# A change to a kernel

A Trainium2 kernel in Tile. Each change is traced through the code before it is run; then its result is given, and at the end why.

## The inputs

From the reference program:

~~~python
kernel_name = 'mk_conv_attn_hybrid_d2_conv_nhwc384_2615e8'
~~~

The reference program's inputs, by name, type and shape:

~~~text
x: float32 [4, 32, 32, 384]
L0_conv_w_q: float32 [384, 384]
L0_conv_b_q: float32 [384]
L0_conv_w_off0: float32 [3, 3, 64, 384]
L0_conv_b_off0: float32 [384]
L0_conv_ln_g: float32 [384]
L0_conv_ln_b: float32 [384]
L0_conv_w_offp: float32 [64, 2]
L0_conv_w_k: float32 [384, 384]
L0_conv_b_k: float32 [384]
L0_conv_w_v: float32 [384, 384]
L0_conv_b_v: float32 [384]
L0_conv_w_out: float32 [384, 384]
L0_conv_b_out: float32 [384]
L0_conv_rpe: float32 [63, 63, 6]
L1_attn_qkv_w: float32 [384, 1152]
L1_attn_qkv_b: float32 [1152]
L1_attn_proj_w: float32 [384, 384]
L1_attn_proj_b: float32 [384]
L1_attn_lambda_k1: float32 [12, 32]
L1_attn_lambda_v1: float32 [12, 32]
L1_attn_lambda_k2: float32 [12, 32]
L1_attn_lambda_v2: float32 [12, 32]
L1_ffn_gate_w: float32 [384, 4]
L1_ffn_gate_b: float32 [4]
L1_ffn_w1: float32 [4, 384, 1536]
L1_ffn_b1: float32 [4, 1536]
L1_ffn_w2: float32 [4, 1536, 384]
L1_ffn_b2: float32 [4, 384]
~~~

## The kernel

This version passes the check below. Parts that the changes do not touch are left out, as marked.

~~~python
import math
from contextlib import ExitStack
import numpy as np
import concourse.bass as bass
import concourse.tile as tile
from concourse import mybir
from concourse.masks import make_identity
from concourse._compat import with_exitstack
F32 = mybir.dt.float32
I32 = mybir.dt.int32
AF = mybir.ActivationFunctionType
ALU = mybir.AluOpType
AX = mybir.AxisListType
PSUM = bass.MemoryType.PSUM
DRAM = bass.MemoryType.DRAM
P = 128
B, HI, WI, NC = 4, 32, 32, 384
N = HI * WI
NB = N // P
CK = NC // P
G, GC = 6, 64
WP = WI + 2
NPIX = (HI + 1) * WP
R_IN = 25
U_LO = 46
U_N = 96
F_N = 64
WIN = 33
WROWS = 17
# ... lines 30 to 35 stand in the diff
    return bass.AP(ap.tensor, ap.offset, dims)
@with_exitstack
def body(
    ctx: ExitStack,
    tc: tile.TileContext,
    x, w_q, b_q, w_off0, b_off0, ln_g, ln_b, w_offp, w_k, b_k, w_v, b_v, w_out, b_out, rpe,
    qkv_w, qkv_b, proj_w, proj_b, lam_k1, lam_v1, lam_k2, lam_v2,
    gate_w, gate_b, w1, b1, w2, b2,
    c_ref, c_base, c_up, c_gauss,
    out,
):
    nc = tc.nc
    ctx.enter_context(nc.allow_non_contiguous_dma(reason="images and small vectors"))
    dram = ctx.enter_context(tc.tile_pool(name="dram", bufs=1, space=DRAM))
    const = ctx.enter_context(tc.tile_pool(name="const", bufs=1))
    xpool = ctx.enter_context(tc.tile_pool(name="x", bufs=1))
    xs_in = x.rearrange("b h w c -> b (h w) c")
    xb = []
    for b in range(B):
        t = xpool.tile([P, NB, NC], F32, tag=f"x{b}", name=f"x{b}")
        nc.sync.dma_start(t, xs_in[b].rearrange("(k p) c -> p k c", p=P))
        xb.append(t)
    ident = const.tile([P, P], F32, tag="ident", name="ident")
    make_identity(nc, ident)
    ones = const.tile([P, P], F32, tag="ones", name="ones")
    nc.vector.memset(ones, 1.0)
    BK, BO, BQ, B1 = CK, 2 * CK, 3 * CK, 4 * CK
    NROW = B1 + E_N * HC
    cols = const.tile([P, NROW], F32, tag="cols", name="cols")
    bw = [const.tile([P, NB, G, 4], F32, tag=f"bw{b}", name=f"bw{b}") for b in range(B)]
    widx = [const.tile([P, NB, G, 2], I32, tag=f"widx{b}", name=f"widx{b}") for b in range(B)]
    q_d = [dram.tile([CK, P, N], F32, tag=f"q_d{b}", name=f"q_d{b}") for b in range(B)]
    k_d = [dram.tile([CK, P, N], F32, tag=f"k_d{b}", name=f"k_d{b}") for b in range(B)]
# ... lines 69 to 74 stand in the diff
        a = pool.tile(shape, F32, tag="rs_a", name=f"{name}_a")
        nc.vector.tensor_scalar(a, var, eps, None, ALU.add)
        r = pool.tile(shape, F32, tag="rs_r", name=f"{name}_r")
        nc.scalar.activation(r, a, AF.Sqrt)
        nc.vector.reciprocal(r, r)
        t = pool.tile(shape, F32, tag="rs_t", name=f"{name}_t")
        nc.vector.tensor_tensor(t, r, r, ALU.mult)
        nc.vector.tensor_tensor(t, t, a, ALU.mult)
        nc.vector.tensor_scalar(t, t, -0.5, 1.5, ALU.mult, ALU.add)
        nc.vector.tensor_tensor(r, r, t, ALU.mult)
        return r
    with tc.tile_pool(name="a_w", bufs=1) as aw, tc.tile_pool(name="a_1", bufs=1) as a1, tc.tile_pool(
        name="a_2", bufs=2
    ) as a2, tc.tile_pool(name="a_s", bufs=2) as asm, tc.tile_pool(
        name="a_mm", bufs=3, space=PSUM
    ) as pmm, tc.tile_pool(name="a_tr", bufs=2, space=PSUM) as ptr, tc.tile_pool(
        name="a_st", bufs=2, space=PSUM
    ) as pst:
        rows = aw.tile([NROW, P], F32, tag="rows", name="rows")
        for at, src, n in (
            (0, b_q, CK),
            (BK, b_k, CK),
            (BO, b_off0, CK),
            (BQ, qkv_b[0:NC], CK),
        ):
            nc.scalar.dma_start(rows[at : at + n, :], src.rearrange("(a p) -> a p", p=P))
        nc.scalar.dma_start(rows[B1:NROW, :], b1.rearrange("e (a p) -> (e a) p", p=P))
# ... lines 102 to 107 stand in the diff
        nc.gpsimd.memset(wc, 0.0)
        w_taps = w_off0.rearrange("i j c d -> c (i j) d")
        for g in range(G):
            r0 = (g % 2) * GC
            nc.sync.dma_start(
                wc[r0 : r0 + GC, :, g // 2, r0 : r0 + GC], w_taps[:, :, g * GC : (g + 1) * GC]
# ... lines 114 to 119 left out
        row_bcast(lng, ln_g)
        lnb = aw.tile([P, NC], F32, tag="lnb", name="lnb")
        row_bcast(lnb, ln_b)
        bv = aw.tile([P, NC], F32, tag="bv", name="bv")
        row_bcast(bv, b_v)
        wp = aw.tile([P, GC, 2], F32, tag="wp", name="wp")
        row_bcast(wp.rearrange("p c t -> p (c t)"), w_offp.rearrange("c t -> (c t)"))
        ref = aw.tile([P, NB, 2], F32, tag="ref", name="ref")
        nc.scalar.dma_start(ref, c_ref)
        base = aw.tile([P, 2, G], F32, tag="base", name="base")
        nc.scalar.dma_start(base, c_base)
# ... lines 131 to 143 left out
        nc.vector.tensor_scalar(uh, u1, 0.5, None, ALU.mult)
# ... lines 145 to 150 left out
        nc.vector.tensor_tensor(
            uv[:, :, K0 + 1 :, 1], uh[:, :, 0 : R_IN - 1], uh[:, :, 1:R_IN], ALU.add
        )
        tv = table.rearrange("(h f u) j -> h u f j", h=G, f=F_N)
        for h in range(G):
            row = u2[:, h, :]
            nc.gpsimd.dma_start(
                tv[h], bass.AP(row.tensor, row.offset, [list(row.ap[0]), [1, F_N], [1, WIN]])
# ... lines 159 to 163 left out
        for b in range(B):
            iv = image(b)
            for e in range(2):
                edge = 0 if e == 0 else HI
                nc.gpsimd.dma_start(iv[:, edge, :, e, :], bc(zero[:, :], 1, WP))
                y0 = 1 - e
                for side in (0, WP - 1):
                    nc.gpsimd.dma_start(iv[:, y0 : y0 + HI, side, e, :], bc(zero[:, :], 1, HI))
        def transposed(dst, src, name):
            for c in range(CK):
                pt = ptr.tile([P, 512], F32, tag="tr", name=f"pt_{name}_{c}")
                for k in range(4):
                    nc.tensor.transpose(
                        pt[:, k * P : (k + 1) * P], src[:, k, c * P : (c + 1) * P], ident
                    )
                if c % 2:
                    nc.scalar.copy(dst[:, c, :], pt)
                else:
                    nc.vector.tensor_copy(dst[:, c, :], pt)
        def front(b):
            xt = xb[b]
            inv = 1.0 / (N * (NC // 32))
            def group_mean(src, name):
                ps = pst.tile([P, 512], F32, tag="st", name=f"ps_{name}")
                for k in range(NB):
                    nc.tensor.matmul(
                        ps[:, :NC], ones, src(k), start=(k == 0), stop=(k == NB - 1)
                    )
                m = asm.tile([P, 32], F32, tag="gm", name=name)
                nc.vector.tensor_reduce(
                    m, ps[:, :NC].rearrange("p (g c) -> p g c", c=12), AX.X, ALU.add
                )
                nc.vector.tensor_scalar(m, m, inv, None, ALU.mult)
# ... lines 197 to 199 left out
            def of_group(m):
                return bc(bc(m[:, :], 1, NB), 3, 12)
# ... lines 202 to 204 left out
            nc.vector.tensor_tensor(by_group(xn), by_group(xt), of_group(m), ALU.subtract)
            sq = []
            for f in range(2):
                t = a2.tile([P, NB // 2, NC], F32, tag="half", bufs=1, name=f"sq{b}_{f}")
                nc.scalar.activation(t, xn[:, 4 * f : 4 * f + 4, :], AF.Square)
                sq.append(t)
            yield
            va = group_mean(lambda k: sq[k // 4][:, k % 4, :], f"gvar{b}")
            r = rstd_of(asm, va, 1e-5, [P, 32], f"grstd{b}")
            nc.vector.tensor_tensor(by_group(xn), by_group(xn), of_group(r), ALU.mult)
            yield
            xnT = a1.tile([P, CK, N], F32, tag="T", name=f"xnT{b}")
# ... lines 217 to 221 left out
            for c in range(CK):
                for f in range(2):
# ... lines 224 to 232 left out
                    nc.scalar.activation(
# ... lines 234 to 236 left out
                        bias=cols[:, c : c + 1],
                    )
                    qt = a2.tile([P, 512], F32, tag="kt", name=f"qt{b}_{c}_{f}")
                    nc.vector.tensor_scalar(qt, ps, cols[:, c : c + 1], None, ALU.add)
# ... lines 241 to 251 left out
            oT = a1.tile([P, CK, N], F32, tag="T", name=f"oT{b}")
            for c in range(CK):
                for f in range(2):
                    ps = pmm.tile([P, 512], F32, tag="mm", name=f"pso{b}_{c}_{f}")
                    for t in range(9):
                        dy, dx = divmod(t, 3)
# ... lines 258 to 264 left out
                    nc.scalar.activation(
# ... lines 266 to 268 left out
                        bias=cols[:, BO + c : BO + c + 1],
# ... lines 270 to 272 left out
            mv = asm.tile([P, NB, 2], F32, tag="mv", name=f"omv{b}")
            for k in range(NB):
                pt = ptr.tile([P, 512], F32, tag="tr", name=f"pt_o{b}_{k}")
# ... lines 276 to 280 left out
                st = asm.tile([P, 6], F32, tag="bn", name=f"obn{b}_{k}")
# ... lines 282 to 284 left out
        def tail(b):
            o, mv = normed[b]
# ... lines 287 to 296 left out
            for t in range(2):
                for f in range(2):
                    blocks = slice(4 * f, 4 * f + 4)
# ... lines 300 to 312 left out
            nc.vector.tensor_scalar(pos, off, HI / 2.0, None, ALU.mult)
            nc.vector.tensor_tensor(pos, pos, bc(ref[:, :, :], 2, G), ALU.add)
            def floor(dst, src, name):
                i = asm.tile([P, NB, G, 2], I32, tag="fl_i", name=f"{name}_i")
                nc.vector.tensor_copy(i, src)
                nc.vector.tensor_copy(dst, i)
                gt = asm.tile([P, NB, G, 2], F32, tag="fl_g", name=f"{name}_g")
                nc.vector.tensor_tensor(gt, dst, src, ALU.is_gt)
                nc.vector.tensor_tensor(dst, dst, gt, ALU.subtract)
            w = asm.tile([P, NB, G, 2], F32, tag="w", name=f"w{b}")
            nc.vector.tensor_scalar(w, pos, 0.5, None, ALU.add)
            fl = asm.tile([P, NB, G, 2], F32, tag="fl", name=f"fl{b}")
            floor(fl, w, f"fl{b}")
            nc.vector.tensor_scalar(fl, fl, 0.0, float(WP - 2), ALU.max, ALU.min)
            nc.vector.tensor_tensor(w, w, fl, ALU.subtract)
            nc.vector.tensor_scalar(w, w, 0.0, 1.0, ALU.max, ALU.min)
            ad = asm.tile([P, NB, G], F32, tag="ad", name=f"ad{b}")
            nc.vector.scalar_tensor_tensor(
                ad, fl[:, :, :, 1], float(WP), fl[:, :, :, 0], ALU.mult, ALU.add
            )
            nc.vector.tensor_tensor(ad, ad, bc(base[:, 0, :], 1, NB), ALU.add)
            pidx = asm.tile([P, NB, G], I32, tag="pidx", name=f"pidx{b}")
            nc.vector.tensor_copy(pidx, ad)
            s = asm.tile([P, NB, G, 2], F32, tag="s", name=f"s{b}")
            nc.vector.tensor_scalar(s, pos, -1.0, 1.0, ALU.mult, ALU.add)
            nc.vector.tensor_scalar(s, s, float(-U_LO), float(F_N - 1 - U_LO), ALU.max, ALU.min)
            fs = asm.tile([P, NB, G, 2], F32, tag="fs", name=f"fs{b}")
            floor(fs, s, f"fs{b}")
            nc.vector.tensor_tensor(s, s, fs, ALU.subtract)
            for t, at in ((1, 0), (0, 2)):
                nc.vector.tensor_scalar(bw[b][:, :, :, at], s[:, :, :, t], -1.0, 1.0, ALU.mult, ALU.add)
                nc.vector.tensor_copy(bw[b][:, :, :, at + 1], s[:, :, :, t])
            nc.vector.scalar_tensor_tensor(
                ad, fs[:, :, :, 0], float(U_N), fs[:, :, :, 1], ALU.mult, ALU.add
            )
            nc.vector.tensor_tensor(ad, ad, bc(base[:, 1, :], 1, NB), ALU.add)
            nc.vector.tensor_copy(widx[b][:, :, :, 0], ad)
            nc.vector.tensor_scalar(widx[b][:, :, :, 1], ad, 16.0, None, ALU.add)
            img_b = img[b][:, :]
            for f in range(2):
                xs = a2.tile([P, NB // 2, NC], F32, tag="xs", name=f"xs{b}_{f}")
                for k4 in range(4):
                    k = 4 * f + k4
                    ga = a2.tile([P, G, 2, 2 * GC], F32, tag="ga", name=f"ga{b}_{k}")
                    for g in range(G):
                        nc.gpsimd.indirect_dma_start(
                            out=ga[:, g].rearrange("p s c -> p (s c)"),
                            out_offset=None,
                            in_=img_b,
                            in_offset=bass.IndirectOffsetOnAxis(ap=pidx[:, k, g : g + 1], axis=0),
                        )
                    d = a2.tile([P, G, 2 * GC], F32, tag="d", name=f"d{b}_{k}")
                    nc.vector.tensor_tensor(d, ga[:, :, 1, :], ga[:, :, 0, :], ALU.subtract)
                    nc.vector.tensor_tensor(d, d, bc(w[:, k, :, 0], 2, 2 * GC), ALU.mult)
                    nc.vector.tensor_tensor(d, d, ga[:, :, 0, :], ALU.add)
                    xk = xs[:, k4, :].rearrange("p (g c) -> p g c", c=GC)
                    nc.vector.tensor_tensor(xk, d[:, :, GC:], d[:, :, :GC], ALU.subtract)
                    nc.vector.tensor_tensor(xk, xk, bc(w[:, k, :, 1], 2, GC), ALU.mult)
                    nc.vector.tensor_tensor(xk, xk, d[:, :, :GC], ALU.add)
# ... lines 372 to 374 left out
                for c in range(CK):
# ... lines 376 to 385 left out
                    nc.vector.tensor_scalar(
                        kt, ps, cols[:, BK + c : BK + c + 1], GC**-0.5, ALU.add, ALU.mult
                    )
                    nc.sync.dma_start(k_d[b][c][:, f * 512 : (f + 1) * 512], kt)
                for k4 in range(4):
# ... lines 391 to 401 left out
                    nc.vector.tensor_tensor(vt, ps[:, :NC], bv, ALU.add)
# ... lines 403 to 405 left out
        for b in range(B + 1):
            ahead = front(b) if b < B else iter(())
            behind = tail(b - 1) if b > 0 else iter(())
            left = True
            while left:
                left = False
                for part in (ahead, ahead, behind):
                    left = next(part, part) is not part or left
    cw_ctx = ExitStack()
    cw = cw_ctx.enter_context(tc.tile_pool(name="c_w", bufs=1))
# ... lines 416 to 420 left out
    row_bcast(bkv, qkv_b[NC : 3 * NC])
    bproj = cw.tile([P, NC], F32, tag="bproj", name="bproj")
    row_bcast(bproj, proj_b)
    gm = cw.tile([P, CK, P], F32, tag="gm", name="gm")
    nc.scalar.dma_start(gm, bc(c_gauss, 1, CK))
    lam = []
    for n, (lk, lv) in enumerate(((lam_k1, lam_v1), (lam_k2, lam_v2))):
        lt = []
        for src in (lk, lv):
            t = cw.tile([P, CK, D1], F32, tag=f"lam{len(lt)}", name=f"lam{n}_{len(lt)}")
            for c in range(CK):
                nc.scalar.dma_start(t[:, c, :], bc(src[4 * c : 4 * c + 4, :], 1, D1))
            lt.append(t)
        nc.vector.tensor_tensor(lt[0], lt[0], lt[1], ALU.mult)
        s = cw.tile([P, CK], F32, tag=f"lams{n}", name=f"lams{n}")
        nc.vector.tensor_reduce(s, lt[0], AX.X, ALU.add)
        nc.scalar.activation(s, s, AF.Exp)
        lam.append(s)
    lf = cw.tile([P, CK], F32, tag="lf", name="lf")
    nc.vector.tensor_tensor(lf, lam[0], lam[1], ALU.subtract)
    lam_init = 0.8 - 0.6 * math.exp(-0.3 * (2 - 1))
    nc.vector.tensor_scalar(lf, lf, lam_init, None, ALU.add)
    nc.vector.tensor_scalar(lf, lf, -1.0, 1.0, ALU.mult, ALU.add)
    nc.vector.tensor_tensor(gm, gm, bc(lf[:, :], 2, P), ALU.mult)
    with tc.tile_pool(name="b_w", bufs=1) as bwp, tc.tile_pool(name="b_qkv", bufs=2) as bq, tc.tile_pool(
        name="b_win", bufs=6
    ) as bwin, tc.tile_pool(name="b_t", bufs=2) as bt, tc.tile_pool(
        name="b_bias", bufs=16
    ) as bbias, tc.tile_pool(name="b_e", bufs=2) as be, tc.tile_pool(
        name="b_at", bufs=1
    ) as bat, tc.tile_pool(name="b_s", bufs=3) as bs, tc.tile_pool(
        name="b_ps", bufs=2, space=PSUM
    ) as bps, tc.tile_pool(name="b_pt", bufs=2, space=PSUM) as bpt, tc.tile_pool(
        name="b_po", bufs=1, space=PSUM
    ) as bpo:
        wo = bwp.tile([P, CK, NC], F32, tag="wo", name="wo")
        nc.scalar.dma_start(wo, w_out.rearrange("(a p) d -> p a d", p=P))
        bo = bwp.tile([P, NC], F32, tag="bo", name="bo")
        row_bcast(bo, b_out)
        table_ap = table[:, :]
        units = [(b, h, f) for b in range(B) for h in range(G) for f in range(2)]
        pairs = {}
        biases = {}
        ao = {}
        attn = {}
        def load(b, c):
            q = bq.tile([P, N], F32, tag="q", name=f"q{b}_{c}")
            nc.sync.dma_start(q, q_d[b][c])
            k = bq.tile([P, N], F32, tag="k", name=f"k{b}_{c}")
# ... lines 470 to 475 left out
        def bias(u, nb):
            b, h, f = u
            win = bwin.tile([P, WROWS * WIN], F32, tag="win", name=f"win{b}_{h}_{f}_{nb}")
            nc.gpsimd.indirect_dma_start(
                out=win,
                out_offset=None,
                in_=table_ap,
                in_offset=bass.IndirectOffsetOnAxis(ap=widx[b][:, nb, h, f : f + 1], axis=0),
# ... lines 484 to 488 left out
            nc.vector.scalar_tensor_tensor(tf, win[:, WIN:], wt[1], tf, ALU.mult, ALU.add)
            o = bbias.tile([P, 16, WI], F32, tag="bias", name=f"bias{b}_{h}_{f}_{nb}")
            nc.scalar.activation(o, t[:, :, 0:WI], AF.Copy, scale=wt[2])
            nc.vector.scalar_tensor_tensor(o, t[:, :, 1:WIN], wt[3], o, ALU.mult, ALU.add)
            biases[u, nb] = o.rearrange("p y x -> p (y x)")
        def scores(u, mb):
# ... lines 495 to 498 left out
            ps = bps.tile([P, N], F32, tag="s", name=f"s{b}_{h}_{f}_{mb}")
            for n in range(2):
# ... lines 501 to 507 left out
                for j in range(4):
                    nb = 4 * n + j
                    nc.tensor.matmul(
                        ps[:, nb * P : (nb + 1) * P],
                        biases[u, nb][:, mb * P : (mb + 1) * P],
                        ident,
# ... lines 514 to 517 left out
        def softmax(u, mb, ps):
            nm = bs.tile([P, 1], F32, tag="nm", name="nm")
            nc.vector.tensor_reduce(nm, ps, AX.X, ALU.max, negate=True)
            e = be.tile([P, N], F32, tag="e", name="e")
            sm = bs.tile([P, 1], F32, tag="sm", name="sm")
            nc.scalar.activation(e, ps, AF.Exp, bias=nm, accum_out=sm)
            ri = bs.tile([P, 1], F32, tag="ri", name="ri")
            nc.vector.reciprocal(ri, sm)
            dg = bs.tile([P, P], F32, tag="dg", name="dg")
            nc.vector.tensor_scalar(dg, ident, ri, None, ALU.mult)
            return e, dg
        def transposed_weights(u, mb, e, dg):
            if mb == 0:
                attn[u] = bat.tile([P, NB, 512], F32, tag="at", name="at{}_{}_{}".format(*u))
            for n in range(2):
                pt = bpt.tile([P, 4, P], F32, tag="pt", name="pt")
                for j in range(4):
                    nb = 4 * n + j
                    nc.tensor.matmul(
                        pt[:, j, :], e[:, nb * P : (nb + 1) * P], dg, start=True, stop=True
                    )
                dst = attn[u][:, 4 * n : 4 * n + 4, mb * P : (mb + 1) * P]
                if n:
                    nc.scalar.copy(dst, pt)
                else:
                    nc.vector.tensor_copy(dst, pt)
        def values(u):
# ... lines 545 to 547 left out
            if b not in ao:
                ao[b] = bat.tile([P, CK, N], F32, tag="ao", name=f"ao{b}")
# ... lines 550 to 561 left out
        def project(b):
            for k in range(NB):
# ... lines 564 to 573 left out
                nc.vector.tensor_tensor(y, po[:, :NC], bo, ALU.add)
                nc.vector.tensor_tensor(xb[b][:, k, :], xb[b][:, k, :], y, ALU.add)
        load(0, 0)
        for nb in range(NB):
            bias(units[0], nb)
# ... lines 579 to 581 left out
        done = None
        for i, (n, mb) in enumerate(steps):
            u = units[n]
            if n + 1 < len(units):
                b2_, h2_, _ = units[n + 1]
                if mb == 0 and (b2_, h2_ // 2) not in pairs:
                    load(b2_, h2_ // 2)
                for nb in share[mb]:
                    bias(units[n + 1], nb)
            e, dg = softmax(u, mb, ps)
            if i + 1 < len(steps):
                n2, mb2 = steps[i + 1]
                ps = scores(units[n2], mb2)
            if done is not None:
                values(done)
                if done[1:] == (G - 1, 1):
                    project(done[0])
                done = None
            transposed_weights(u, mb, e, dg)
            if mb == 3:
                done = u
# ... lines 603 to 615 stand in the diff
            st = small.tile([P, 6], F32, tag="bn", name=f"{name}bn{b}_{k}")
            nc.vector.bn_stats(st, xb[b][:, k, :])
            nc.vector.bn_aggr(mv[:, k, :], st)
        r = rstd_of(small, mv[:, :, 1], 1e-5, [P, NB], f"{name}r{b}")
        for k in range(NB):
            t = pool.tile([P, NC], F32, tag="ln", name=f"{name}{b}_{k}")
            nc.vector.tensor_scalar(
                t, xb[b][:, k, :], mv[:, k, 0:1], r[:, k : k + 1], ALU.subtract, ALU.mult
            )
            yield k, t
    with tc.tile_pool(name="c_1", bufs=1) as c1, tc.tile_pool(name="c_2", bufs=2) as c2, tc.tile_pool(
# ... lines 627 to 633 stand in the diff
                pt = ctr.tile([P, CK, P], F32, tag="tr", name=f"c_tr{b}_{k}")
                for c in range(CK):
                    nc.tensor.transpose(pt[:, c, :], t[:, c * P : (c + 1) * P], ident)
                nc.scalar.copy(xT[:, :, k * P : (k + 1) * P], pt)
            fm = c1.tile([P, NB, 2 * NC], F32, tag="fm", name=f"fm{b}")
            for k in range(NB):
                kv = c2.tile([P, 2 * NC], F32, tag="kv", name=f"kv{b}_{k}")
                for n in range(2):
                    ps = cmm.tile([P, 512], F32, tag="mm", name=f"c_kv{b}_{k}_{n}")
                    for cc in range(CK):
                        nc.tensor.matmul(
                            ps[:, :NC],
                            xT[:, cc, k * P : (k + 1) * P],
# ... lines 647 to 650 left out
                    nc.vector.tensor_tensor(
                        kv[:, n * NC : (n + 1) * NC], ps[:, :NC], bkv[:, n * NC : (n + 1) * NC], ALU.add
                    )
                ex = c2.tile([P, 2 * NC], F32, tag="ex", name=f"ex{b}_{k}")
                nc.vector.tensor_scalar(ex, kv, 0.0, None, ALU.min)
                nc.scalar.activation(ex, ex, AF.Exp)
                nc.vector.scalar_tensor_tensor(fm[:, k, :], kv, 0.0, ex, ALU.max, ALU.add)
            qT = c1.tile([P, CK, N], F32, tag="qT", name=f"c_qT{b}")
            for c in range(CK):
                for f in range(2):
                    ps = cmm.tile([P, 512], F32, tag="mm", name=f"c_q{b}_{c}_{f}")
                    for cc in range(CK):
                        nc.tensor.matmul(
                            ps,
                            qkvw[:, cc, c * P : (c + 1) * P],
                            xT[:, cc, f * 512 : (f + 1) * 512],
# ... lines 667 to 669 left out
                    nc.vector.tensor_scalar(
                        qT[:, c, f * 512 : (f + 1) * 512],
                        ps,
                        cols[:, BQ + c : BQ + c + 1],
                        D1**-0.5,
                        ALU.add,
                        ALU.mult,
                    )
            pa = ca.tile([P, CK, P], F32, tag="a", name=f"pa{b}")
            for c in range(CK):
                for k in range(NB):
                    nc.tensor.matmul(
                        pa[:, c, :],
                        fm[:, k, c * P : (c + 1) * P],
                        fm[:, k, NC + c * P : NC + (c + 1) * P],
                        start=(k == 0),
                        stop=(k == NB - 1),
# ... lines 687 to 693 stand in the diff
                    nc.tensor.matmul(
                        ps, am[:, c, :], qT[:, c, f * 512 : (f + 1) * 512], start=True, stop=True
                    )
                    nc.scalar.copy(oT[:, c, f * 512 : (f + 1) * 512], ps)
            for k in range(NB):
                ps = cmm.tile([P, 512], F32, tag="mm", name=f"c_y{b}_{k}")
                for c in range(CK):
                    nc.tensor.matmul(
                        ps[:, :NC],
                        oT[:, c, k * P : (k + 1) * P],
                        projw[:, c, :],
                        start=(c == 0),
                        stop=(c == CK - 1),
                    )
# ... lines 708 to 840 stand in the diff
    "L0_conv_b_out", "L0_conv_rpe", "L1_attn_qkv_w", "L1_attn_qkv_b", "L1_attn_proj_w", "L1_attn_proj_b",
    "L1_attn_lambda_k1", "L1_attn_lambda_v1", "L1_attn_lambda_k2", "L1_attn_lambda_v2", "L1_ffn_gate_w",
    "L1_ffn_gate_b", "L1_ffn_w1", "L1_ffn_b1", "L1_ffn_w2", "L1_ffn_b2",
]
def _constants():
    tok = np.arange(N).reshape(NB, P).T
    c_ref = np.stack([tok % WI, tok // WI], -1).astype(np.float32)
    g = np.arange(G)
    base = np.stack([g * NPIX, (g * F_N + U_LO) * U_N + U_LO])
    c_base = np.broadcast_to(base, (P, 2, G)).astype(np.float32)
    c_up = np.zeros((R_IN, U_N), np.float32)
    for u in range(U_N):
        k, odd = divmod(u - U_LO, 2)
        for row, weight in ((k, 0.5 if odd else 1.0), (k + 1, 0.5 if odd else 0.0)):
            if 1 <= row <= R_IN:
                c_up[row - 1, u] += weight
# ... lines 857 to 862 left out
def kernel(**inputs):
# ... lines 864 to 868 left out
    for name, value in given.items():
        a = np.ascontiguousarray(value)
        arrays[f"in_{name}"] = a
        args.append(
            nc.dram_tensor(f"in_{name}", a.shape, mybir.dt.from_np(a.dtype), kind="ExternalInput").ap()
        )
    args.append(nc.dram_tensor("out_0", (B, HI, WI, NC), F32, kind="ExternalOutput").ap())
# ... lines 876 to 879 left out
~~~

## The check

Each version is built for the chip and then run in the instruction-level simulator with its race detector on. The run must end, and the outputs must be finite and agree with the reference within bounds. A version can fail by a data race, a semaphore race, a deadlock, NaN or inf, wrong values, a read of memory that it has not written, or a refusal by the build. The simulator fills memory that was never written with NaN and refuses most reads of bytes that still belong to an earlier tile. Tile gives a tile its slot at its first write; tiles of one tag take their slots in the order in which the code first writes them, while other ready work may be reordered; a deadlock over slots is found when the kernel is built.

## Change 1, to the kernel above

~~~diff
--- before.py
+++ after.py
@@ -30,6 +30,10 @@
 H1, D1 = 12, 32
 E_N, HID = 4, 1536
 HC = HID // P
+CAP = N * B + 512
+ROWS = E_N * CAP + 2048
+PHASES = [(0, 512, 1), (1, 512, 4), (2, 512, 4), (3, 512, 4), (3, 256, 9)]
+N_BLK = sum(p[2] for p in PHASES)
 def bc(ap, axis, n):
     dims = [list(d) for d in ap.ap]
     dims.insert(axis, [0, n])
@@ -69,6 +73,9 @@
     v_d = [dram.tile([N, NC], F32, tag=f"v_d{b}", name=f"v_d{b}") for b in range(B)]
     img = [dram.tile([G * NPIX, 2 * GC], F32, tag=f"img{b}", name=f"img{b}") for b in range(B)]
     table = dram.tile([G * F_N * U_N, WIN], F32, tag="table", name="table")
+    xl_d = dram.tile([ROWS, NC], F32, tag="xl_d", name="xl_d")
+    yl_d = dram.tile([ROWS, NC], F32, tag="yl_d", name="yl_d")
+    b1_d = dram.tile([E_N, P, HC], F32, tag="b1_d", name="b1_d")
     def row_bcast(dst, src):
         nc.scalar.dma_start(dst, bc(src, 0, P))
     def rstd_of(pool, var, eps, shape, name):
@@ -102,6 +109,9 @@
         pt = ptr.tile([P, 512], F32, tag="tr", name="pt_rows")
         nc.tensor.transpose(pt[:, :NROW], rows, ident[:NROW, :NROW])
         nc.vector.tensor_copy(cols, pt[:, :NROW])
+        nc.sync.dma_start(
+            b1_d.rearrange("e p a -> p e a"), cols[:, B1:NROW].rearrange("p (e a) -> p e a", e=E_N)
+        )
         wq = aw.tile([P, CK, NC], F32, tag="wq", name="wq")
         nc.sync.dma_start(wq, w_q.rearrange("(a p) d -> p a d", p=P))
         wc = aw.tile([P, 9, CK, P], F32, tag="wc", name="wc")
@@ -603,13 +613,27 @@
         values(done)
         project(done[0])
     dw0 = ctx.enter_context(tc.tile_pool(name="d_w0", bufs=1, side="right"))
-    def expert(pool, e):
-        t1 = pool.tile([P, CK, HID], F32, tag="w1", name=f"w1_{e}")
-        nc.sync.dma_start(t1, w1[e].rearrange("(a p) d -> p a d", p=P))
-        t2 = pool.tile([P, HC, NC], F32, tag="w2", name=f"w2_{e}")
-        nc.sync.dma_start(t2, w2[e].rearrange("(a p) d -> p a d", p=P))
-        return t1, t2
-    experts = {0: expert(dw0, 0)}
+    rt = ctx.enter_context(tc.tile_pool(name="rt", bufs=1, side="right"))
+    tri = rt.tile([P, P], F32, tag="tri", name="tri")
+    nc.gpsimd.affine_select(
+        tri, ones, pattern=[[1, P]], compare_op=ALU.is_gt, fill=0.0, base=0, channel_multiplier=-1
+    )
+    gw = rt.tile([P, CK, E_N], F32, tag="gw", name="gw")
+    nc.scalar.dma_start(gw, gate_w.rearrange("(a p) e -> p a e", p=P))
+    gb = rt.tile([P, E_N], F32, tag="gb", name="gb")
+    row_bcast(gb, gate_b)
+    slots = [rt.tile([P, NB, 2], I32, tag=f"slots{b}", name=f"slots{b}") for b in range(B)]
+    swt = [rt.tile([P, NB, 2], F32, tag=f"swt{b}", name=f"swt{b}") for b in range(B)]
+    run = rt.tile([P, E_N], F32, tag="run", name="run")
+    at = rt.tile([P, E_N], F32, tag="at", name="at")
+    for e in range(E_N):
+        nc.gpsimd.memset(run[:, e : e + 1], float(e * CAP))
+        nc.gpsimd.memset(at[:, e : e + 1], float(e * CAP))
+    num = rt.tile([1, 16], F32, tag="num", name="num")
+    num_i = rt.tile([1, 16], I32, tag="num_i", name="num_i")
+    nc.gpsimd.iota(num_i, pattern=[[1, 16]], base=0, channel_multiplier=0)
+    nc.vector.tensor_copy(num, num_i)
+    btab = rt.tile([1, N_BLK, 2], I32, tag="btab", name="btab")
     def layer_norm(pool, small, b, name):
         mv = small.tile([P, NB, 2], F32, tag="mv", name=f"{name}mv{b}")
         for k in range(NB):
@@ -627,7 +651,145 @@
         name="c_s", bufs=2
     ) as cs, tc.tile_pool(name="c_mm", bufs=4, space=PSUM) as cmm, tc.tile_pool(
         name="c_tr", bufs=2, space=PSUM
-    ) as ctr, tc.tile_pool(name="c_a", bufs=1, space=PSUM) as ca:
+    ) as ctr, tc.tile_pool(name="c_a", bufs=1, space=PSUM) as ca, tc.tile_pool(
+        name="c_g", bufs=1, space=PSUM
+    ) as cg:
+        def gate(b):
+            tn = c1.tile([P, NB, NC], F32, tag="tn", name=f"tn{b}")
+            pg = cg.tile([P, 3, NB, E_N], F32, tag="g", name=f"pg{b}")
+            mv = cs.tile([P, NB, 2], F32, tag="mv", name=f"d_lnmv{b}")
+            for k in range(NB):
+                st = cs.tile([P, 6], F32, tag="bn", name=f"d_lnbn{b}_{k}")
+                nc.vector.bn_stats(st, xb[b][:, k, :])
+                nc.vector.bn_aggr(mv[:, k, :], st)
+            r = rstd_of(cs, mv[:, :, 1], 1e-5, [P, NB], f"d_lnr{b}")
+            for k in range(NB):
+                nc.vector.tensor_scalar(
+                    tn[:, k, :], xb[b][:, k, :], mv[:, k, 0:1], r[:, k : k + 1], ALU.subtract, ALU.mult
+                )
+                pt = ctr.tile([P, CK, P], F32, tag="tr", name=f"d_tr{b}_{k}")
+                for c in range(CK):
+                    nc.tensor.transpose(pt[:, c, :], tn[:, k, c * P : (c + 1) * P], ident)
+                tT = c2.tile([P, CK, P], F32, tag="tT", name=f"d_tT{b}_{k}")
+                nc.scalar.copy(tT, pt)
+                for c in range(CK):
+                    nc.tensor.matmul(
+                        pg[:, 0, k, :], tT[:, c, :], gw[:, c, :], start=(c == 0), stop=(c == CK - 1)
+                    )
+            sc = cs.tile([P, NB, E_N], F32, tag="sc", name=f"sc{b}")
+            nc.vector.tensor_tensor(sc, pg[:, 0], bc(gb[:, :], 1, NB), ALU.add)
+            mx = cs.tile([P, NB], F32, tag="mx", name=f"mx{b}")
+            nc.vector.tensor_reduce(mx, sc, AX.X, ALU.max)
+            nc.vector.tensor_tensor(sc, sc, bc(mx[:, :], 2, E_N), ALU.subtract)
+            nc.scalar.activation(sc, sc, AF.Exp)
+            nc.vector.tensor_reduce(mx, sc, AX.X, ALU.add)
+            nc.vector.reciprocal(mx, mx)
+            nc.vector.tensor_tensor(sc, sc, bc(mx[:, :], 2, E_N), ALU.mult)
+            cnt = cs.tile([P, NB, E_N], F32, tag="cnt", name=f"cnt{b}")
+            gt = cs.tile([P, NB], F32, tag="gt", name=f"gt{b}")
+            for e in range(E_N):
+                first = True
+                for j in range(E_N):
+                    if j == e:
+                        continue
+                    dst = cnt[:, :, e] if first else gt
+                    nc.vector.tensor_tensor(
+                        dst, sc[:, :, j], sc[:, :, e], ALU.is_ge if j < e else ALU.is_gt
+                    )
+                    if not first:
+                        nc.vector.tensor_tensor(cnt[:, :, e], cnt[:, :, e], gt, ALU.add)
+                    first = False
+            nc.vector.tensor_scalar(cnt, cnt, 1.5, None, ALU.is_lt)
+            nc.vector.tensor_tensor(sc, sc, cnt, ALU.mult)
+            nc.vector.tensor_reduce(mx, sc, AX.X, ALU.add)
+            nc.vector.tensor_scalar(mx, mx, 1e-9, None, ALU.add)
+            nc.vector.reciprocal(mx, mx)
+            nc.vector.tensor_tensor(sc, sc, bc(mx[:, :], 2, E_N), ALU.mult)
+            nc.tensor.matmul(pg[:, 1], tri, cnt, start=True, stop=True)
+            nc.tensor.matmul(pg[:, 2], ones, cnt, start=True, stop=True)
+            pre = cs.tile([P, NB, E_N], F32, tag="pre", name=f"pre{b}")
+            nc.vector.tensor_copy(pre[:, 0, :], run)
+            for k in range(1, NB):
+                nc.vector.tensor_tensor(pre[:, k, :], pre[:, k - 1, :], pg[:, 2, k - 1, :], ALU.add)
+            nc.vector.tensor_tensor(run, pre[:, NB - 1, :], pg[:, 2, NB - 1, :], ALU.add)
+            nc.vector.tensor_tensor(pre, pre, pg[:, 1], ALU.add)
+            sel = cs.tile([P, 2, NB, E_N], F32, tag="sel", name=f"sel{b}")
+            nc.vector.memset(sel[:, 1, :, 0], 0.0)
+            nc.vector.tensor_copy(sel[:, 1, :, 1], cnt[:, :, 0])
+            for e in range(2, E_N):
+                nc.vector.tensor_tensor(sel[:, 1, :, e], sel[:, 1, :, e - 1], cnt[:, :, e - 1], ALU.add)
+            nc.vector.tensor_tensor(sel[:, 1], sel[:, 1], cnt, ALU.mult)
+            nc.vector.tensor_tensor(sel[:, 0], cnt, sel[:, 1], ALU.subtract)
+            for s_ in range(2):
+                t = cs.tile([P, NB, E_N], F32, tag="selt", name=f"selt{b}_{s_}")
+                nc.vector.tensor_tensor(t, sel[:, s_], pre, ALU.mult)
+                sl = cs.tile([P, NB], F32, tag="sl", name=f"sl{b}_{s_}")
+                nc.vector.tensor_reduce(sl, t, AX.X, ALU.add)
+                nc.vector.tensor_copy(slots[b][:, :, s_], sl)
+                t = cs.tile([P, NB, E_N], F32, tag="selt", name=f"selw{b}_{s_}")
+                nc.vector.tensor_tensor(t, sel[:, s_], sc, ALU.mult)
+                nc.vector.tensor_reduce(swt[b][:, :, s_], t, AX.X, ALU.add)
+            for k in range(NB):
+                for s_ in range(2):
+                    i = nc.gpsimd.indirect_dma_start(
+                        out=xl_d[:, :],
+                        out_offset=bass.IndirectOffsetOnAxis(ap=slots[b][:, k, s_ : s_ + 1], axis=0),
+                        in_=tn[:, k, :],
+                        in_offset=None,
+                    )
+                    scatters.append(i)
+            i0 = 0
+            for ph, size, n in PHASES:
+                if ph == b:
+                    last = i0 + n == N_BLK
+                    s1 = lambda w, nm: cs.tile([1, w], F32, tag=f"r_{nm}", name=f"r_{nm}{i0}")
+                    a = s1(E_N, "a")
+                    nc.vector.tensor_tensor(a, run[0:1, :], at[0:1, :], ALU.subtract)
+                    nc.vector.tensor_scalar(
+                        a, a, float(size - 1 if last else 0), 1.0 / size, ALU.add, ALU.mult
+                    )
+                    ai = cs.tile([1, E_N], I32, tag="r_ai", name=f"r_ai{i0}")
+                    nc.vector.tensor_copy(ai, a)
+                    fl = s1(E_N, "fl")
+                    nc.vector.tensor_copy(fl, ai)
+                    g_ = s1(E_N, "g")
+                    nc.vector.tensor_tensor(g_, fl, a, ALU.is_gt)
+                    nc.vector.tensor_tensor(fl, fl, g_, ALU.subtract)
+                    pa = s1(E_N, "pa")
+                    nc.vector.memset(pa[:, 0:1], 0.0)
+                    for e in range(1, E_N):
+                        nc.vector.tensor_tensor(
+                            pa[:, e : e + 1], pa[:, e - 1 : e], fl[:, e - 1 : e], ALU.add
+                        )
+                    v = s1(E_N, "v")
+                    nc.vector.scalar_tensor_tensor(
+                        v, pa, float(-size), at[0:1, :], ALU.mult, ALU.add
+                    )
+                    row = s1(16, "row")
+                    nc.vector.tensor_scalar(row, num, float(size), v[:, 0:1], ALU.mult, ALU.add)
+                    ex = s1(16, "ex")
+                    nc.vector.memset(ex, 0.0)
+                    dv = s1(E_N, "dv")
+                    nc.vector.tensor_tensor(dv[:, 1:], v[:, 1:], v[:, : E_N - 1], ALU.subtract)
+                    for e in range(1, E_N):
+                        ind = s1(16, "ind")
+                        nc.vector.tensor_scalar(ind, num, pa[:, e : e + 1], None, ALU.is_ge)
+                        nc.vector.tensor_tensor(ex, ex, ind, ALU.add)
+                        nc.vector.scalar_tensor_tensor(
+                            row, ind, dv[:, e : e + 1], row, ALU.mult, ALU.add
+                        )
+                    nc.vector.tensor_copy(btab[:, i0 : i0 + n, 0], ex[:, :n])
+                    nc.vector.tensor_copy(btab[:, i0 : i0 + n, 1], row[:, :n])
+                    if not last:
+                        nc.vector.tensor_scalar(pa, pa, -1.0, float(n), ALU.mult, ALU.add)
+                        nc.vector.tensor_scalar(pa, pa, 0.0, None, ALU.max)
+                        nc.vector.tensor_tensor(pa, pa, fl, ALU.min)
+                        nc.vector.scalar_tensor_tensor(
+                            at[0:1, :], pa, float(size), at[0:1, :], ALU.mult, ALU.add
+                        )
+                i0 += n
+        scatters = []
+        scattered = []
         for b in range(B):
             xT = c1.tile([P, CK, N], F32, tag="xT", name=f"c_xT{b}")
             for k, t in layer_norm(c2, cs, b, "c_ln"):
@@ -687,7 +849,7 @@
                     )
             am = c2.tile([P, CK, P], F32, tag="am", name=f"am{b}")
             nc.vector.tensor_tensor(am, pa, gm, ALU.mult)
-            oT = c1.tile([P, CK, N], F32, tag="oT", name=f"c_oT{b}")
+            oT = c1.tile([P, CK, N], F32, tag="xT", name=f"c_oT{b}")
             for c in range(CK):
                 for f in range(2):
                     ps = cmm.tile([P, 512], F32, tag="mm", name=f"c_o{b}_{c}_{f}")
@@ -708,133 +870,124 @@
                 y = c2.tile([P, NC], F32, tag="y", name=f"c_ysb{b}_{k}")
                 nc.vector.tensor_tensor(y, ps[:, :NC], bproj, ALU.add)
                 nc.vector.tensor_tensor(xb[b][:, k, :], xb[b][:, k, :], y, ALU.add)
+            gate(b)
+            scattered.append(len(scatters))
     cw_ctx.close()
-    NBT = B * NB
-    with tc.tile_pool(name="d_x", bufs=1) as dx, tc.tile_pool(name="d_w1", bufs=1) as dw1, tc.tile_pool(
-        name="d_2", bufs=2
-    ) as d2p, tc.tile_pool(name="d_s", bufs=2) as ds_:
-        gw = dx.tile([P, CK, E_N], F32, tag="gw", name="gw")
-        nc.scalar.dma_start(gw, gate_w.rearrange("(a p) e -> p a e", p=P))
-        gb = dx.tile([P, E_N], F32, tag="gb", name="gb")
-        row_bcast(gb, gate_b)
-        b2t = dx.tile([P, E_N, NC], F32, tag="b2t", name="b2t")
-        row_bcast(b2t.rearrange("p e c -> p (e c)"), b2.rearrange("e c -> (e c)"))
-        experts[1] = expert(dw1, 1)
-        xT = [dx.tile([P, CK, N], F32, tag=f"xT{b}", name=f"d_xT{b}") for b in range(B)]
-        sc = dx.tile([P, NBT, E_N], F32, tag="sc", name="sc")
-        with tc.tile_pool(name="d_tr", bufs=3, space=PSUM) as dtr, tc.tile_pool(
-            name="d_g", bufs=2, space=PSUM
-        ) as dg_:
-            for b in range(B):
-                pg = dg_.tile([P, NB, E_N], F32, tag="g", name=f"pg{b}")
-                for k, t in layer_norm(d2p, ds_, b, "d_ln"):
-                    pt = dtr.tile([P, CK, P], F32, tag="tr", name=f"d_tr{b}_{k}")
-                    for c in range(CK):
-                        nc.tensor.transpose(pt[:, c, :], t[:, c * P : (c + 1) * P], ident)
-                    nc.scalar.copy(xT[b][:, :, k * P : (k + 1) * P], pt)
-                    for c in range(CK):
-                        nc.tensor.matmul(
-                            pg[:, k, :],
-                            xT[b][:, c, k * P : (k + 1) * P],
-                            gw[:, c, :],
-                            start=(c == 0),
-                            stop=(c == CK - 1),
-                        )
-                nc.vector.tensor_tensor(
-                    sc[:, b * NB : (b + 1) * NB, :], pg, bc(gb[:, :], 1, NB), ALU.add
+    out_t = out.rearrange("b h w c -> b (h w) c")
+    with tc.tile_pool(name="d_w1", bufs=1) as dw1, tc.tile_pool(name="d_2", bufs=2) as d2p, tc.tile_pool(
+        name="d_h", bufs=3
+    ) as dh, tc.tile_pool(name="d_g", bufs=4) as dgp, tc.tile_pool(
+        name="d_ph", bufs=2, space=PSUM
+    ) as dph, tc.tile_pool(name="d_tr", bufs=2, space=PSUM) as dtr, tc.tile_pool(
+        name="d_acc", bufs=1, space=PSUM
+    ) as dacc:
+        blocks = [(b, size) for b, size, n in PHASES for _ in range(n)]
+        SP = [mybir.EngineType.SP]
+        stores = []
+        def fetch(i):
+            b, size = blocks[i]
+            why = "the table is made of clipped counts"
+            e = nc.values_load(
+                btab[0:1, i, 0:1], engines=SP, min_val=0, max_val=E_N - 1,
+                skip_runtime_bounds_check_because=why,
+            )
+            r = nc.values_load(
+                btab[0:1, i, 1:2], engines=SP, min_val=0, max_val=ROWS - size,
+                skip_runtime_bounds_check_because=why,
+            )
+            pool = dw1 if i % 2 else dw0
+            xr = d2p.tile([P, 4, NC], F32, tag="xr", name=f"xr{i}")
+            nc.sync.dma_start(
+                xr[:, : size // P, :],
+                xl_d[bass.DynSlice(r, size), :].rearrange("(k p) c -> p k c", p=P),
+            )
+            t1 = pool.tile([P, CK, HID], F32, tag="w1", name=f"w1_{i}")
+            nc.sync.dma_start(
+                t1, w1[bass.DynSlice(e, 1)].rearrange("o (a p) d -> p (o a) d", p=P)
+            )
+            t2 = pool.tile([P, HC, NC], F32, tag="w2", name=f"w2_{i}")
+            nc.sync.dma_start(
+                t2, w2[bass.DynSlice(e, 1)].rearrange("o (a p) d -> p (o a) d", p=P)
+            )
+            c1_ = d2p.tile([P, HC], F32, tag="b1c", name=f"b1c{i}")
+            nc.sync.dma_start(c1_, b1_d[bass.DynSlice(e, 1)].rearrange("o p a -> (o p) a"))
+            r2 = d2p.tile([P, NC], F32, tag="b2r", name=f"b2r{i}")
+            nc.sync.dma_start(r2, bc(b2[bass.DynSlice(e, 1)].rearrange("o c -> (o c)"), 0, P))
+            return dict(size=size, r=r, xr=xr, w1=t1, w2=t2, b1=c1_, b2=r2)
+        def turn(d, i):
+            d["xT"] = xT = d2p.tile([P, CK, 512], F32, tag="dxT", name=f"d_xT{i}")
+            for c in range(CK):
+                pt = dtr.tile([P, 512], F32, tag="tr", name=f"e_tr{i}_{c}")
+                for k in range(d["size"] // P):
+                    nc.tensor.transpose(
+                        pt[:, k * P : (k + 1) * P], d["xr"][:, k, c * P : (c + 1) * P], ident
+                    )
+                nc.vector.tensor_copy(xT[:, c, : d["size"]], pt[:, : d["size"]])
+        def hidden(d, hc):
+            n = d["size"]
+            ph = dph.tile([P, 512], F32, tag="ph", name="ph")
+            for c in range(CK):
+                nc.tensor.matmul(
+                    ph[:, :n],
+                    d["w1"][:, c, hc * P : (hc + 1) * P],
+                    d["xT"][:, c, :n],
+                    start=(c == 0),
+                    stop=(c == CK - 1),
                 )
-            mx = dx.tile([P, NBT], F32, tag="mx", name="mx")
-            nc.vector.tensor_reduce(mx, sc, AX.X, ALU.max)
-            nc.vector.tensor_tensor(sc, sc, bc(mx[:, :], 2, E_N), ALU.subtract)
-            nc.scalar.activation(sc, sc, AF.Exp)
-            nc.vector.tensor_reduce(mx, sc, AX.X, ALU.add)
-            nc.vector.reciprocal(mx, mx)
-            nc.vector.tensor_tensor(sc, sc, bc(mx[:, :], 2, E_N), ALU.mult)
-            cnt = dx.tile([P, NBT, E_N], F32, tag="cnt", name="cnt")
-            gt = dx.tile([P, NBT], F32, tag="gt", name="gt")
-            for e in range(E_N):
-                first = True
-                for j in range(E_N):
-                    if j == e:
-                        continue
-                    dst = cnt[:, :, e] if first else gt
-                    nc.vector.tensor_tensor(
-                        dst, sc[:, :, j], sc[:, :, e], ALU.is_ge if j < e else ALU.is_gt
-                    )
-                    if not first:
-                        nc.vector.tensor_tensor(cnt[:, :, e], cnt[:, :, e], gt, ALU.add)
-                    first = False
-            nc.vector.tensor_scalar(cnt, cnt, 1.5, None, ALU.is_lt)
-            nc.vector.tensor_tensor(sc, sc, cnt, ALU.mult)
-            nc.vector.tensor_reduce(mx, sc, AX.X, ALU.add)
-            nc.vector.tensor_scalar(mx, mx, 1e-9, None, ALU.add)
-            nc.vector.reciprocal(mx, mx)
-            nc.vector.tensor_tensor(sc, sc, bc(mx[:, :], 2, E_N), ALU.mult)
-            for b in range(B):
-                for k in range(NB):
-                    for e in range(E_N):
-                        nc.vector.scalar_tensor_tensor(
-                            xb[b][:, k, :],
-                            b2t[:, e, :],
-                            sc[:, b * NB + k, e : e + 1],
-                            xb[b][:, k, :],
-                            ALU.mult,
-                            ALU.add,
-                        )
-        out_t = out.rearrange("b h w c -> b (h w) c")
-        with tc.tile_pool(name="d_h", bufs=3) as dh, tc.tile_pool(
-            name="d_ph", bufs=4, space=PSUM
-        ) as dph, tc.tile_pool(name="d_acc", bufs=1, space=PSUM) as dacc:
-            work = [(e, tb, hc) for e in range(E_N) for tb in range(2 * B) for hc in range(HC)]
-            def hidden(e, tb, hc):
-                t1, _ = experts[e]
-                b, f = divmod(tb, 2)
-                ph = dph.tile([P, 512], F32, tag="ph", name="ph")
-                for c in range(CK):
-                    nc.tensor.matmul(
-                        ph,
-                        t1[:, c, hc * P : (hc + 1) * P],
-                        xT[b][:, c, f * 512 : (f + 1) * 512],
-                        start=(c == 0),
-                        stop=(c == CK - 1),
-                    )
-                h = dh.tile([P, 512], F32, tag="h", name="h")
-                at = B1 + e * HC + hc
-                nc.scalar.activation(h, ph, AF.Gelu, bias=cols[:, at : at + 1])
-                return h
-            h = hidden(*work[0])
-            acc = None
-            for i, (e, tb, hc) in enumerate(work):
-                if tb == 0 and hc == 0 and 1 <= e < E_N - 1:
-                    experts[e + 1] = expert(dw0 if (e + 1) % 2 == 0 else dw1, e + 1)
-                nxt = hidden(*work[i + 1]) if i + 1 < len(work) else None
+            h = dh.tile([P, 512], F32, tag="h", name="h")
+            nc.scalar.activation(h[:, :n], ph[:, :n], AF.Gelu, bias=d["b1"][:, hc : hc + 1])
+            return h
+        cur = fetch(0)
+        turn(cur, 0)
+        h = hidden(cur, 0)
+        for i in range(N_BLK):
+            nxt = None
+            for hc in range(HC):
+                if hc == 1 and i + 1 < N_BLK:
+                    nxt = fetch(i + 1)
+                if hc == HC - 3 and nxt:
+                    turn(nxt, i + 1)
+                if hc + 1 < HC:
+                    h2 = hidden(cur, hc + 1)
+                else:
+                    h2 = hidden(nxt, 0) if nxt else None
+                nk = cur["size"] // P
                 if hc == 0:
                     acc = [
-                        dacc.tile([P, 512], F32, tag=f"acc{s}", name=f"acc{s}_{e}_{tb}") for s in range(4)
+                        dacc.tile([P, 512], F32, tag=f"acc{s}", name=f"acc{s}_{i}") for s in range(nk)
                     ]
-                for s in range(4):
+                for s in range(nk):
                     nc.tensor.matmul(
                         acc[s][:, :NC],
                         h[:, s * P : (s + 1) * P],
-                        experts[e][1][:, hc, :],
+                        cur["w2"][:, hc, :],
                         start=(hc == 0),
                         stop=(hc == HC - 1),
                     )
-                if hc == HC - 1:
-                    b, f = divmod(tb, 2)
-                    for s in range(4):
-                        k = 4 * f + s
-                        nc.vector.scalar_tensor_tensor(
-                            xb[b][:, k, :],
-                            acc[s][:, :NC],
-                            sc[:, b * NB + k, e : e + 1],
-                            xb[b][:, k, :],
-                            ALU.mult,
-                            ALU.add,
-                        )
-                        if e == E_N - 1:
-                            nc.sync.dma_start(out_t[b, k * P : (k + 1) * P, :], xb[b][:, k, :])
-                h = nxt
+                h = h2
+            y = d2p.tile([P, 4, NC], F32, tag="y", name=f"y{i}")
+            for s in range(nk):
+                nc.vector.tensor_tensor(y[:, s, :], acc[s][:, :NC], cur["b2"], ALU.add)
+            st = nc.sync.dma_start(
+                yl_d[bass.DynSlice(cur["r"], cur["size"]), :].rearrange("(k p) c -> p k c", p=P),
+                y[:, :nk, :],
+            )
+            stores.append(st)
+            cur = nxt
+        for b in range(B):
+            for k in range(NB):
+                for s_ in range(2):
+                    ga = dgp.tile([P, NC], F32, tag="yg", name=f"yg{b}_{k}_{s_}")
+                    nc.gpsimd.indirect_dma_start(
+                        out=ga,
+                        out_offset=None,
+                        in_=yl_d[:, :],
+                        in_offset=bass.IndirectOffsetOnAxis(ap=slots[b][:, k, s_ : s_ + 1], axis=0),
+                    )
+                    nc.vector.scalar_tensor_tensor(
+                        xb[b][:, k, :], ga, swt[b][:, k, s_ : s_ + 1], xb[b][:, k, :], ALU.mult, ALU.add
+                    )
+                nc.sync.dma_start(out_t[b, k * P : (k + 1) * P, :], xb[b][:, k, :])
 _INS = [
     "x", "L0_conv_w_q", "L0_conv_b_q", "L0_conv_w_off0", "L0_conv_b_off0", "L0_conv_ln_g", "L0_conv_ln_b",
     "L0_conv_w_offp", "L0_conv_w_k", "L0_conv_b_k", "L0_conv_w_v", "L0_conv_b_v", "L0_conv_w_out",
~~~

### Trace

1. Hunks in order.
 - Constants: `CAP`=4096+512=4608, `ROWS`=4·4608+2048=20480, `PHASES`, and `N_BLK`=1+4+4+4+9=22.
 - DRAM tiles `xl_d`, `yl_d` [20480,384] and `b1_d`.
 - `b1_d` is filled from `cols`.
 - `expert` goes. Pool `rt` comes, with `tri`, `gw`, `gb`, `slots`, `swt`, `run`, `at`, `num`, `btab`.
 - PSUM pool `cg` and `gate(b)`: layer norm, gating, slot numbers, scatter to `xl_d`, block table.
 - `oT` takes tag `xT`.
 - The dense expert phase becomes 22 dynamic blocks with `fetch`, `turn`, `hidden`, a store to `yl_d` and a final gather.

2. PSUM. Attention phase: `cmm` 4 + `ctr` 2 + `ca` 1 + `cg` 1 = 8 banks; `pg` holds 3·8·4·4=384 B, one bank. Expert phase: `dph` 2 + `dtr` 2 + four `acc` tags = 8. Both just fit the 8 banks.

3. SBUF in the attention phase, per partition.
 - const 5888, x 49152, `d_w0` 18432+18432=36864, `rt` about 1504.
 - `c_w` about 25440, taking the unseen `qkvw` and `projw` at their natural sizes.
 - `c_1`: tn 12288 + xT 12288 + fm 24576 + qT 12288 = 61440.
 - `c_2`: 2·(1536+3072+3072+1536+1536+1536)=24576.
 - `c_s`: about 2·1472=2944.
 - Sum 207808, against about 208 KiB. It fits with about 5 KB left, given those unseen sizes. The expert phase is smaller: about 49+6+37+37+40+6+6+2 KB.

4. Shared tag `xT`, one slot: can `oT` deadlock against `xT`? `xT`'s readers are the kv and q matmuls, which come before `am` and `oT`. The next image's `xT` waits on the projection reads of `oT`, issued earlier. No cycle.

5. Gate groups in one bank. `pg[:, 0, k, :]` runs c=0..2 with start at c=0, and k groups follow one another, so no group is open when the next start clears the bits. `pg[:, 1]` and `pg[:, 2]` are single matmuls. The Trainium skill's PSUM page says that a start clears bits and leaves data, so finished columns survive.

6. Slot numbers. `tri` keeps 1 where j−p>0, so `tri` as stationary gives the exclusive count over partitions; `ones` gives totals. `pre[:, 0]` is `run`, later k add the previous totals, and `run` then takes the last. `run` starts at e·4608 and an expert takes at most 4096 rows, so regions are disjoint. `cnt` has exactly two ones per token, because ties go to the lower index (`is_ge if j < e`). `sel[:, 1]` marks the second chosen expert and `sel[:, 0]` the first. Sound.

7. Do the planned 512-row blocks always hold 512 written rows? After image 0, 2048 assignments over four experts: (2048−4·511)/512>0, so one full block exists. Image 1: 4096−512=3584, and (3584−2044)/512=3.008, so at least four. Images 2 and 3: 6144−2560=3584 and 8192−4608=3584, again four. `at` advances by `size` times min(max(n−pa,0),fl), matching. These 13 blocks cover 6656 written rows.

8. Last phase, size 256, n=9. Remaining rows: 8192−6656=1536. The sum of rounded-up counts is at most (1536+4·255)/256, so 9: all rows are covered. `row` is 256·num+v with v=at−256·pa, stepped by `dv` per expert; `num` has 16 entries, n=9 suffices. Bounds hold: the highest possible start leaves room through the 2048 spare rows. So addresses are legal.

9. What do those nine blocks read? 9·256=2304 rows fetched, of which 1536 were scattered. Thus 768 rows of `xl_d` are read in every run without having been written, whatever the routing. Who writes them? The only writers of `xl_d` are the `indirect_dma_start` calls with `out=xl_d[:, :]`, at rows given by `slots`. No memset or zero DMA to `xl_d` is in the diff. In the left-out lines the tile could not be initialised, since the diff itself introduces it.

10. Path of those rows. `xr` is loaded with `xl_d[bass.DynSlice(r, size), :]`, and unwritten bytes are NaN in the simulator. `turn` feeds them to `nc.tensor.transpose`, then `xT`, the `w1` matmul as moving columns, Gelu, the `w2` matmul and `y`. Could they stay harmless? In the matmuls each token keeps its own column or row, so they would reach only `yl_d` rows that no slot names. That holds for the output if the transpose moves data purely. The Trainium skill's TensorE page describes a transpose as `out = in.T @ identity`; taken as arithmetic, a NaN row times zero spoils every token of its 128-row group, and those are gathered. Either way NaN passes through PE, Gelu and VectorE on the way.

11. Ordering. `scatters`, `scattered` and `stores` are filled but nothing uses them. Does anything then order scatter before fetch? `xl_d` is a pool tile, and the scatters name its whole extent, so the later dynamic reads overlap them and dependencies are tracked. Likewise the `yl_d` gathers name the whole tile after all stores. The `btab` writes precede the `values_load` calls in code. Tracked.

12. Block pipeline. `fetch(i+1)` at hc=1 uses the other weight pool; its previous holder, block i−1, has finished issuing. `acc` of block i+1 is first written after the `y` adds of block i. `turn` at hc=9 precedes `hidden(nxt, 0)` at hc=11. For 256-row blocks `nk`=2, and only the written `[:n]` parts of `ph`, `h`, `xT` and `y` are read. No cycle.

13. Remaining operands. The Pool memsets, `iota` and `affine_select` touch SBUF only. `b1_d` is written whole from `cols[:, B1:NROW]`, 48 columns = 4·12. The bias `d["b1"][:, hc : hc + 1]` is [P,1]. Final sums: weights `swt` are normalised and `b2` is added inside `y`, equal to the old weighted bias.

14. Weighing. Placement, banks, routing counts and ordering close. The certain event is the reading of 768 unwritten `xl_d` rows in the last nine blocks. The NaN heading fits best, because the fill turns the omission in `xl_d` into NaN values. A pass remains possible only if NaN confined to ungathered rows is tolerated. The forecast is failure by NaN.

Verdict before the run: it produces NaN or inf (chance of passing: 25 in 100).

### Result

The version produced NaN or inf.

~~~text
NonfiniteError: xl_d_104 has 95616 nan elements, 97.265625%
~~~

## Trying a fix

Step 9 found it. The 97.265625% makes the checked read 98304 = 256·384 elements, one `fetch` of a size-256 block; 95616 = 249·384, so 249 of its rows in `xl_d` were never scattered. A zero fill before the scatters supplies them.

~~~diff
--- before.py
+++ after.py
@@ -635,4 +635,7 @@
     nc.vector.tensor_copy(num, num_i)
     btab = rt.tile([1, N_BLK, 2], I32, tag="btab", name="btab")
+    xz = rt.tile([P, NC], F32, tag="xz", name="xz")
+    nc.vector.memset(xz, 0.0)
+    nc.sync.dma_start(xl_d.rearrange("(k p) c -> p k c", p=P), bc(xz[:, :], 1, ROWS // P))
     def layer_norm(pool, small, b, name):
         mv = small.tile([P, NB, 2], F32, tag="mv", name=f"{name}mv{b}")
~~~

One DMA writes all 20480 rows of `xl_d` with zeros; the scatters come later in code and name the whole tile, so they should wait for it. Every block then reads finite rows. `xz` takes 1536 B per partition of the roughly 5 KB estimated free. The first failure may have hidden a fault in the later stores or in the gathers from the partly written `yl_d`, but those name only stored rows. A pass is likely. Chance of passing: 80 in 100.

The patched version passed the check.

The run confirms that filled rows let the check pass; the patched version was not run on a chip. It cures the fault, since every row of `xl_d` is really written before it is loaded. It adds an order: the first scatter has to wait for the fill of all 20480 rows, padding or not. `yl_d` stays partly unwritten, but its gathers read stored rows alone, so no other place needs mending.

## Why change 1 failed

By the stated check, memory never written holds NaN, and a block load of it fails even where no slot names the rows. Before the change the dense expert phase loaded no padding, as it ran over every token. On a chip the harm is unclear: stale NaN or inf bits in filler rows matter only if they spread within a 128-row group in the transpose, `out = in.T @ identity` by the Trainium skill's TensorE page.

The trace in hindsight. The forecast was right, by the true cause. Step 9 decided it, with step 8's count of the remaining rows behind it; both hold.

Step 11 is false in a detail: "nothing uses them". `scattered.append(len(scatters))` reads `scatters`; only `scattered` and `stores` stay unread. Its conclusion on ordering does not rest on this, and the patched version's pass agrees with it.

The result settles step 14's doubt: NaN in rows that a block loads is not tolerated, even where no slot gathers them. The report names `xl_d` itself, so step 10's "Either way NaN passes through PE, Gelu and VectorE on the way" did not come about in the run, and its question about the transpose stays open. Step 3's sum rests on left-out sizes of `qkvw` and `projw`.

To carry over. When a change replaces dense work by fixed-size blocks over rows scattered by routing, compare rows loaded with rows written, and find who writes the padding rows before the first block load.
